# Both stages of the audio-tower kernel (tokeniser and retention, then expert routing and FFN) placed in one engine block

A Trainium2 kernel in raw Bass, reviewed for correctness before it was run.

## The reference

~~~python
import numpy as np
import jax
import jax.numpy as jnp
def _softmax(x, axis=-1):
    return jax.nn.softmax(x, axis=axis)
def _gelu(x):
    return jax.nn.gelu(x, approximate=True)
def _silu(x):
    return jax.nn.silu(x)
def _sigmoid(x):
    return jax.nn.sigmoid(x)
def _layernorm(x, axis=-1, eps=1e-05):
    m = jnp.mean(x, axis=axis, keepdims=True)
    v = jnp.var(x, axis=axis, keepdims=True)
    return (x - m) / jnp.sqrt(v + eps)
def _scatter_add(tgt, idx, src, axis=0):
    return tgt.at[idx].add(src)
def _segment_sum(src, seg, n):
    return jax.ops.segment_sum(src, seg, n)
kernel_name = 'mk_audio_tower_d1_tok_audfeat512_r4_913191'
def setup_inputs(seed: int=0):
    np.random.seed(seed)
    _w = jnp.asarray
    def _rec_inputs():
        import jax
        import jax.numpy as jnp
        _rk = jax.random.key(seed)
        x = -0.000520686 + 1.00062 * jax.random.normal(jax.random.fold_in(_rk, 1), (16, 32, 750), jnp.float32)
        return x
    x = _rec_inputs()
    def _L0_tok_setup():
        import jax, jax.numpy as jnp
        import numpy as np
        ALPHA = 0.1
        def ewma(y, alpha=ALPHA):
            y_t = jnp.swapaxes(y, 0, 1)
            def step(carry, xt):
                c = alpha * xt + (1.0 - alpha) * carry
                return (c, c)
            _, out = jax.lax.scan(step, y_t[0], y_t[1:])
            out = jnp.concatenate([y_t[:1], out], axis=0)
            return jnp.swapaxes(out, 0, 1)
        key = jax.random.key(seed)
        k1, k2, k3, k4, k5 = jax.random.split(key, 5)
        B, C, T, D = (32, 32, 512, 128)
        x = jax.random.normal(k1, (B, C, T), dtype=jnp.float32)
        W_ve = jax.random.normal(k2, (D, C), dtype=jnp.float32) * (1.0 / np.sqrt(C))
        b_ve = jax.random.normal(k3, (D,), dtype=jnp.float32) * 0.01
        W_lin = jax.random.normal(k4, (D, D), dtype=jnp.float32) * (1.0 / np.sqrt(D))
        b_lin = jax.random.normal(k5, (D,), dtype=jnp.float32) * 0.01
        return {'x': x, 'W_ve': W_ve, 'b_ve': b_ve, 'W_lin': W_lin, 'b_lin': b_lin}
    _L0_tok_all = _L0_tok_setup()
    _L0_tok_in = {k: v for k, v in _L0_tok_all.items() if k in ('W_ve', 'b_ve', 'W_lin', 'b_lin')}
    del _L0_tok_all
    def _L0_attn_setup():
        import jax, jax.numpy as jnp
        import numpy as np
        import math
        HEADS = 8
        key = jax.random.key(seed)
        ks = jax.random.split(key, 9)
        B, T, E = (2, 512, 128)
        s = 1.0 / math.sqrt(E)
        return {'x': jax.random.normal(ks[0], (B, T, E), jnp.float32), 'wq': jax.random.normal(ks[1], (E, E), jnp.float32) * s, 'bq': jax.random.normal(ks[2], (E,), jnp.float32) * s, 'wk': jax.random.normal(ks[3], (E, E), jnp.float32) * s, 'bk': jax.random.normal(ks[4], (E,), jnp.float32) * s, 'wv': jax.random.normal(ks[5], (E, E), jnp.float32) * s, 'bv': jax.random.normal(ks[6], (E,), jnp.float32) * s, 'wg': jax.random.normal(ks[7], (E, E), jnp.float32) * s, 'bg': jax.random.normal(ks[8], (E,), jnp.float32) * s}
    _L0_attn_all = _L0_attn_setup()
    _L0_attn_in = {k: v for k, v in _L0_attn_all.items() if k in ('wq', 'bq', 'wk', 'bk', 'wv', 'bv', 'wg', 'bg')}
    del _L0_attn_all
    def _L0_ffn_setup():
        import jax, jax.numpy as jnp
        import numpy as np
        B, T, D = (4, 2048, 128)
        E, F, CAP = (8, 512, 1024)
        key = jax.random.key(seed)
        ks = jax.random.split(key, 6)
        s = 0.02
        return {'x': jax.random.normal(ks[0], (B, T, D), dtype=jnp.float32), 'Wr': jax.random.normal(ks[1], (D, E), dtype=jnp.float32) * s, 'W1': jax.random.normal(ks[2], (E, D, F), dtype=jnp.float32) * s, 'b1': jax.random.normal(ks[3], (E, F), dtype=jnp.float32) * s, 'W2': jax.random.normal(ks[4], (E, F, D), dtype=jnp.float32) * s, 'b2': jax.random.normal(ks[5], (E, D), dtype=jnp.float32) * s}
    _L0_ffn_all = _L0_ffn_setup()
    _L0_ffn_in = {k: v for k, v in _L0_ffn_all.items() if k in ('Wr', 'W1', 'b1', 'W2', 'b2')}
    del _L0_ffn_all
    return {'x': x, 'L0_tok_W_ve': _L0_tok_in['W_ve'], 'L0_tok_b_ve': _L0_tok_in['b_ve'], 'L0_tok_W_lin': _L0_tok_in['W_lin'], 'L0_tok_b_lin': _L0_tok_in['b_lin'], 'L0_attn_wq': _L0_attn_in['wq'], 'L0_attn_bq': _L0_attn_in['bq'], 'L0_attn_wk': _L0_attn_in['wk'], 'L0_attn_bk': _L0_attn_in['bk'], 'L0_attn_wv': _L0_attn_in['wv'], 'L0_attn_bv': _L0_attn_in['bv'], 'L0_attn_wg': _L0_attn_in['wg'], 'L0_attn_bg': _L0_attn_in['bg'], 'L0_ffn_Wr': _L0_ffn_in['Wr'], 'L0_ffn_W1': _L0_ffn_in['W1'], 'L0_ffn_b1': _L0_ffn_in['b1'], 'L0_ffn_W2': _L0_ffn_in['W2'], 'L0_ffn_b2': _L0_ffn_in['b2']}
def reference(x, L0_tok_W_ve, L0_tok_b_ve, L0_tok_W_lin, L0_tok_b_lin, L0_attn_wq, L0_attn_bq, L0_attn_wk, L0_attn_bk, L0_attn_wv, L0_attn_bv, L0_attn_wg, L0_attn_bg, L0_ffn_Wr, L0_ffn_W1, L0_ffn_b1, L0_ffn_W2, L0_ffn_b2):
    import jax
    import jax.numpy as jnp
    def _L0_tok_ref(x, W_ve, b_ve, W_lin, b_lin):
        import jax, jax.numpy as jnp
        import numpy as np
        ALPHA = 0.1
        def ewma(y, alpha=ALPHA):
            y_t = jnp.swapaxes(y, 0, 1)
            def step(carry, xt):
                c = alpha * xt + (1.0 - alpha) * carry
                return (c, c)
            _, out = jax.lax.scan(step, y_t[0], y_t[1:])
            out = jnp.concatenate([y_t[:1], out], axis=0)
            return jnp.swapaxes(out, 0, 1)
        xt = jnp.transpose(x, (0, 2, 1))
        B, T, C = xt.shape
        x_diff = jnp.concatenate([jnp.zeros((B, 1, C), dtype=xt.dtype), xt[:, 1:, :] - xt[:, :-1, :]], axis=1)
        x_emb = jnp.einsum('btc,dc->btd', x_diff, W_ve) + b_ve
        x_lr = ewma(x_emb)
        x_rl = jnp.flip(ewma(jnp.flip(x_emb, axis=1)), axis=1)
        x_smooth = (x_lr + x_rl) * 0.5
        return jnp.einsum('btd,ed->bte', x_smooth, W_lin) + b_lin
    def _L0_attn_ref(x, wq, bq, wk, bk, wv, bv, wg, bg):
        import jax, jax.numpy as jnp
        import numpy as np
        import math
        HEADS = 8
        B, T, E = x.shape
        H = HEADS
        D = E // H
        gammas = 1.0 - 2.0 ** (-5.0 - jnp.arange(H, dtype=jnp.float32))
        q = (x @ wq.T + bq).reshape(B, T, H, D)
        k = (x @ wk.T + bk).reshape(B, T, H, D)
        v = (x @ wv.T + bv).reshape(B, T, H, D)
        idx = jnp.arange(T)
        rel = idx[None, :] - idx[:, None]
        decay = jnp.where(rel[None] >= 0, gammas[:, None, None] ** rel[None].astype(jnp.float32), 0.0)
        scores = jnp.einsum('bihd,bjhd->bhij', q, k) / math.sqrt(D)
        scores = scores * decay[None]
        out = jnp.einsum('bhij,bjhd->bihd', scores, v).reshape(B, T, E)
        gate = jax.nn.silu(x @ wg.T + bg)
        return gate * out
    def _L0_ffn_ref(x, Wr, W1, b1, W2, b2):
        import jax, jax.numpy as jnp
        import numpy as np
        B, T, D = (4, 2048, 128)
        E, F, CAP = (8, 512, 1024)
        Bb, Tt, Dd = x.shape
        N = Bb * Tt
        C = min(CAP, N)
        x_flat = x.reshape(N, Dd)
        logits = x_flat @ Wr
        probs = jax.nn.softmax(logits, axis=0)
        vals, idx = jax.lax.top_k(probs.T, C)
        selected = x_flat[idx]
        h = jax.nn.gelu(jnp.einsum('ecd,edf->ecf', selected, W1) + b1[:, None, :], approximate=False)
        out_e = jnp.einsum('ecf,efd->ecd', h, W2) + b2[:, None, :]
        weighted = vals[..., None] * out_e
        output = jnp.zeros_like(x_flat).at[idx.reshape(-1)].add(weighted.reshape(-1, Dd))
        return output.reshape(Bb, Tt, Dd)
    h = _L0_tok_ref(x, L0_tok_W_ve, L0_tok_b_ve, L0_tok_W_lin, L0_tok_b_lin)
    h = h + _L0_attn_ref(_layernorm(h, axis=-1), L0_attn_wq, L0_attn_bq, L0_attn_wk, L0_attn_bk, L0_attn_wv, L0_attn_bv, L0_attn_wg, L0_attn_bg)
    h = h + _L0_ffn_ref(_layernorm(h, axis=-1), L0_ffn_Wr, L0_ffn_W1, L0_ffn_b1, L0_ffn_W2, L0_ffn_b2)
    return h
_drawn_inputs = setup_inputs
def setup_inputs(seed=0):
    import zlib
    import numpy as np
    out = dict(_drawn_inputs(seed))
    spreads = {}
    factors = {'L0_ffn_Wr': 64.0,
     'L0_ffn_W1': 64.0,
     'L0_ffn_b1': 200.0,
     'L0_ffn_W2': 64.0,
     'L0_ffn_b2': 200.0}
    for name, (base, spread) in spreads.items():
        noise = np.random.default_rng([zlib.crc32(name.encode()), seed]).standard_normal(out[name].shape)
        drawn = base * np.exp(spread * noise) if base else spread * noise
        out[name] = jnp.asarray(drawn.astype(out[name].dtype))
    for name, factor in factors.items():
        out[name] = (out[name] * factor).astype(out[name].dtype)
    return out
~~~

## The kernel before

This version passed the check below.

Parts that the change does not touch are left out, as marked.

~~~python
from contextlib import ExitStack
import numpy as np
import concourse.bass as bass
from concourse import mybir
F32 = mybir.dt.float32
BF16 = mybir.dt.bfloat16
I32 = mybir.dt.int32
U32 = mybir.dt.uint32
ALU = mybir.AluOpType
ACT = mybir.ActivationFunctionType
AX_X = mybir.AxisListType.X
B, CH, T, D = 16, 32, 750, 128
H, DH = 8, 16
C = 125
NC = T // C
HALF = NC // 2
N = B * T
E, F, CAP = 8, 512, 1024
FT = F // 128
G = CAP // 128
TILES = N // C
RUN = 4
RUNS = TILES // RUN
ROW = D + E + 2
MEAN_AT = D + E
RSTD_AT = D + E + 1
ALPHA = 0.1
EPS = 1e-5
ROUNDS = 16
DVE_PART = 500
HOT_PARTS = 3
BIG = 3e38
UNROLL = 4
# ... lines 34 to 40 left out
BANKS = 4
ROW_BUFS = 3
SPLIT = 2 * D + 2 * DH
BLOCKS = 4
PER_BLOCK = B // BLOCKS
SMOOTH_AT = {PER_BLOCK * j - 6: j for j in range(2, BLOCKS)}
NORM_AT = {PER_BLOCK * j - 5: j for j in range(1, BLOCKS)}
VARIANCE_AT = {PER_BLOCK * j - 4: j for j in range(1, BLOCKS)}
POWER_AT = {PER_BLOCK * j - 3: j for j in range(1, BLOCKS)}
SPREAD_AT = {PER_BLOCK * j - 2: j for j in range(1, BLOCKS)}
# ... lines 51 to 75 left out
ORDER = unit_order()
AT = {u: k for k, u in enumerate(ORDER)}
UNITS = sorted({u for u, _ in ORDER if u[0] != "a"})
PAIRS = NC // 2
# ... lines 80 to 83 left out
CONSTS = {}
FIRST = D + CH + 1 + 1 + E + 128 + 128 + 1 + 4 + 128
# ... lines 86 to 103 left out
        "ones": np.ones((128, 128)),
        "mask": ((p[:, None, None] >= i[None, None, :]) * gamma[None, ::DH, None] ** p[:, None, None]).reshape(128, H * C),
        "gate_decay": gamma[:, None] ** (-i[None, :]) / np.sqrt(DH),
        "k_decay": gamma[None, :] ** p[:, None],
        "state_decay": np.where(np.arange(NC - 1)[None, None, :] > 0, gamma[:, None, None] ** C,
                                np.zeros((128, 32, NC - 1))).reshape(128, 32 * (NC - 1)),
        "pair_decay": (head[:, None] % 2 == np.arange(32)[None, :] // DH) * gamma[:, None] ** C,
        "parity": (head[:, None] % 2 == np.arange(2)[None, :]),
        "same_expert": (p[:, None] % E == p[None, :] % E),
        "earlier_row": (p[:, None] % E == p[None, :] % E) & (p[:, None] // E < p[None, :] // E),
        "expert_of": (p[:, None] % E == np.arange(E)[None, :]),
        "k_of": np.broadcast_to(np.arange(1, 4)[None, :], (128, 3)),
        "same_twice": 2.0 * (p[:, None] % E == p[None, :] % E),
        "sign_base": np.broadcast_to(np.array([0, T - DVE_PART, T])[None, :], (128, 3)),
        "partition": p[:, None],
        "half": np.full((128, NC * PER_BLOCK), -0.5),
        "numbers": np.broadcast_to(np.concatenate([
            np.repeat(np.arange(128), RUN), np.repeat(np.arange(G), RUN),
            (np.arange(B)[None, :] * NC + np.arange(NC)[:, None]).reshape(-1)])[None, :],
            (128, (128 + G) * RUN + TILES)),
    }
    at = 0
    cols = []
    for name, a in parts.items():
        CONSTS[name] = (at, a.shape[1])
        at += a.shape[1]
        cols.append(a.astype(np.float32))
    return np.ascontiguousarray(np.concatenate(cols, axis=1))
def program(nc, x, w1, b1, w2, b2, consts, bias_row, out):
    constants()
    rows_dram = nc.dram_tensor("rows_dram", (N, ROW), F32).ap()
    out_rows = out.rearrange("b t d -> (b t) d")
    x_rows = x.rearrange("b c t -> (b c) t")
    out_items = out.rearrange("b (c p) d -> b p c d", p=C)
    row_items = rows_dram.rearrange("(b c p) d -> b p c d", c=NC, p=C)
    with ExitStack() as ctx:
        def sb(name, shape, dt=F32):
            return ctx.enter_context(nc.sbuf_tensor(name, shape, dt))
        def psum(name, shape, dt=F32):
            return ctx.enter_context(nc.psum_tensor(name, shape, dt))
        def sem(name):
            return ctx.enter_context(nc.semaphore(name))
        cst = sb("cst", [128, consts.shape[1]])
        numbers16 = sb("numbers16", [128, (128 + G) * RUN + TILES], BF16)
        def const(name, rows=128):
            at, n = CONSTS[name]
            return cst[0:rows, at:at + n]
        ident = const("ident")
        logits = sb("logits", [C, NC, B * E])
        row_sb = [sb(f"row_sb{k}", [C, NC, ROW]) for k in range(ROW_BUFS)]
        stage1 = ExitStack()
        def s1(name, shape, dt=F32):
            return stage1.enter_context(nc.sbuf_tensor(name, shape, dt))
        we_d = s1("we_d", [D, CH + 1])
        wec_d = s1("wec_d", [D, CH + 1])
        o_rhs = s1("o_rhs", [D, D + E])
        h_w = s1("h_w", [97, D + E])
        a_blk = s1("a_blk", [128, 128])
        a_twice = s1("a_twice", [128, 1])
        b_eps = s1("b_eps", [C, 1])
        w_raw = s1("w_raw", [98, 4, D])
        xin = s1("xin", [128, BLOCKS, T])
        diff = s1("diff", [128, T])
        last_diff = s1("last_diff", [128, 1])
        keep9 = s1("keep9", [128, T])
        fwd = s1("fwd", [128, T])
        bwd = s1("bwd", [128, T])
        smooth = s1("smooth", [128, BLOCKS, T])
        prod = s1("prod", [128, T])
        var_tok = s1("var_tok", [C, NC, PER_BLOCK])
        rstd_tok = s1("rstd_tok", [C, NC, PER_BLOCK])
        root = s1("root", [C, NC * PER_BLOCK])
        root_guess = s1("root_guess", [C, NC * PER_BLOCK])
        root_step = s1("root_step", [C, 2, NC * PER_BLOCK])
        root_table = s1("root_table", [128, 1])
        rstd_wide = s1("rstd_wide", [C, NC, PER_BLOCK, CH])
        s_norm = [s1(f"s_norm{k}", [128, T]) for k in range(2)]
        rstd_rows = [s1(f"rstd_rows{k}", [128, T]) for k in range(2)]
        e_in = [s1(f"e_in{k}", [98, T]) for k in range(PER_BLOCK)]
        r_in = [s1(f"r_in{k}", [97, T]) for k in range(PER_BLOCK)]
        q = [s1(f"q{k}", [D, T]) for k in range(2)]
        q_split = [s1(f"q_split{k}", [D, 2, T]) for k in range(2)]
        k_feat = [s1(f"k_feat{k}", [D, T]) for k in range(2)]
        k_tok = s1("k_tok", [C, NC, D])
        v_split = [s1(f"v_split{k}", [C, NC, SPLIT]) for k in range(2)]
        gate = [s1(f"gate{k}", [D, T]) for k in range(2)]
        prob = [s1(f"prob{k}", [C, H // 2, 2, 2 * C]) for k in range(2)]
        attn = [s1(f"attn{k}", [D, T]) for k in range(2)]
        products = s1("products", [D, 32, NC - 1])
        state = s1("state", [D, 32, NC - 1])
        stats2 = s1("stats2", [C, NC, 6])
        moments2 = s1("moments2", [C, NC, 2])
        def p1(name, shape):
            return stage1.enter_context(nc.psum_tensor(name, shape, F32))
        bank = [p1(f"bank{k}", [128, 512]) for k in range(BANKS)]
        ps_score = p1("ps_score", [128, 4, 512])
        embedding_in = sem("embedding_in")
        consts_in = sem("consts_in")
        x_in = [sem(f"x_in{k}") for k in range(BLOCKS)]
        setup_pe = sem("setup_pe")
        setup_act = sem("setup_act")
        squares_set = sem("squares_set")
        ones_set = sem("ones_set")
        zeros_set = sem("zeros_set")
        diff_done = sem("diff_done")
        fwd_done = sem("fwd_done")
        bwd_done = sem("bwd_done")
        smooth_done = sem("smooth_done")
        rstd1_done = sem("rstd1_done")
        rooted = sem("rooted")
        root_stepped = sem("root_stepped")
        variances_done = sem("variances_done")
        rstd_spread = sem("rstd_spread")
        normed = sem("normed")
        e_loaded = [sem(f"e_loaded{k}") for k in range(PER_BLOCK)]
        r_loaded = [sem(f"r_loaded{k}") for k in range(PER_BLOCK)]
        filled = {u: sem(f"filled_{u}") for u in UNITS}
        read = {u: sem(f"read_{u}") for u in UNITS}
        split_done = sem("split_done")
        valued = sem("valued")
        gated = sem("gated")
        low_scored = sem("low_scored")
        high_scored = sem("high_scored")
        low_masked = sem("low_masked")
        high_copied = sem("high_copied")
        high_masked = sem("high_masked")
        state_done = sem("state_done")
        gate_done = sem("gate_done")
        stats2_done = sem("stats2_done")
        moments2_step = sem("moments2_step")
        rstd2_done = sem("rstd2_done")
        row_done = sem("row_done")
        logits_kept = sem("logits_kept")
        h2_out = [sem(f"h2_out{k}") for k in range(ROW_BUFS)]
        rows_out = [sem(f"rows_out{k}") for k in range(ROW_BUFS)]
        block = nc.Block()
        stage1.enter_context(block)
        def chunk(c):
            return slice(c * C, (c + 1) * C)
        def pair(p):
            return slice(lower(p) * C, (lower(p) + 2) * C)
        def half_of(k):
            return slice(k * HALF * C, (k + 1) * HALF * C)
        def all_steps(step):
            for n in range(-1, B + 2):
                own = n if 0 <= n < B else None
                after = n + 1 if n + 1 < B else None
                before = n - 1 if 1 <= n <= B else None
                last = n - 2 if n >= 2 else None
                step(n, own, after, before, last)
        @block.sync
        def _(sp):
            sp.dma_start(cst[:, 0:FIRST], consts[:, 0:FIRST]).then_inc(embedding_in, 16)
            ident_at = CONSTS["ident"][0]
            sp.dma_start(o_rhs[:, 0:D], consts[:, ident_at:ident_at + D]).then_inc(embedding_in, 16)
            sp.dma_start(cst[:, FIRST:], consts[:, FIRST:]).then_inc(consts_in, 16)
            for at in (0, 64):
                sp.dma_start(w_raw[at + CH + 1:at + CH + 2, :, :].rearrange("p k d -> p (k d)"),
                             bias_row[:, :]).then_inc(consts_in, 16)
            def load(it):
                j, lo, slot = it // PER_BLOCK, it % PER_BLOCK * CH, it % PER_BLOCK
                mine = slice(lo, lo + CH)
                if it < PER_BLOCK:
                    sp.wait_ge(ones_set, 4 * PER_BLOCK)
                sp.wait_ge(smooth_done, j + 1)
                if j:
                    sp.wait_ge(filled["o1"], it - PER_BLOCK + 1)
                for at in (0, 64):
                    sp.dma_start(r_in[slot][at:at + CH, :], smooth[mine, j, :]).then_inc(r_loaded[slot], 16)
                sp.wait_ge(normed, 2 * j + 2)
                sp.wait_ge(read["r1"], j + 1)
                if j:
                    sp.wait_ge(filled["v0"], it - PER_BLOCK + 1)
                    sp.wait_ge(filled["v1"], it - PER_BLOCK + 1)
                for at in (0, 64):
                    sp.dma_start(e_in[slot][at:at + CH, :], s_norm[j % 2][mine, :]).then_inc(e_loaded[slot], 16)
                    if it:
                        sp.dma_start(e_in[slot][at + CH:at + CH + 1, :],
                                     rstd_rows[j % 2][lo:lo + 1, :]).then_inc(e_loaded[slot], 16)
            load(0)
            def step(n, own, after, before, last):
                if n + 2 < B:
                    load(n + 2)
                if last is not None:
                    slot = last % ROW_BUFS
                    sp.wait_ge(row_done, last + 1)
                    sp.dma_start(row_items[last:last + 1].rearrange("a p c d -> (a p) c d"),
                                 row_sb[slot][:, :, :]).then_inc(rows_out[slot], 16)
                if before is not None:
                    slot = before % ROW_BUFS
                    sp.wait_ge(read["o1"], before + 1)
                    sp.dma_start(out_items[before:before + 1].rearrange("a p c d -> (a p) c d"),
                                 row_sb[slot][:, :, 0:D]).then_inc(h2_out[slot], 16)
            all_steps(step)
        @block.tensor
        def _(pe):
            pe.wait_ge(embedding_in, 16 * 2)
            pe.matmul(bank[1][:, 0:CH + 1], const("lin_T"), const("ve"), start=True, stop=True)
            pe.matmul(bank[2][:, 0:E], const("centre"), const("router"), start=True, stop=True).then_inc(setup_pe, 1)
            pe.wait_ge(setup_act, 1)
            pe.matmul(bank[3][:, 0:CH + 1], const("centre"), we_d[:, :], start=True, stop=True).then_inc(setup_pe, 1)
            pe.wait_ge(setup_act, 2)
            centred = wec_d[:, 0:CH].unsqueeze(1).broadcast_to([D, PER_BLOCK, CH])
            for g in range(PER_BLOCK):
                rows = slice(g * CH, (g + 1) * CH)
                pe.matmul(bank[0][rows, 0:128], wec_d[:, 0:CH], centred, start=True, stop=True, skip_group_check=True)
                pe.matmul(bank[0][rows, 128:129], wec_d[:, 0:CH], wec_d[:, CH:CH + 1], start=True, stop=True,
                          skip_group_check=True)
            pe.matmul(bank[2][0:C, 0:1], wec_d[:, CH:CH + 1].broadcast_to([D, C]), wec_d[:, CH:CH + 1],
                      start=True, stop=True).then_inc(setup_pe, 1)
            for at in (0, 64):
                m = pe.matmul(ps_score[at:at + CH + 1, 0, 0:D + E], we_d[:, :], o_rhs[:, :], start=True, stop=True)
            m.then_inc(setup_pe, 1)
            def projection_weights():
                pe.wait_ge(consts_in, 16 * 3)
                for at in (0, 64):
                    m = pe.matmul(ps_score[at:at + CH + 1, 1, :], wec_d[:, :], const("projections"), start=True, stop=True)
                m.then_inc(setup_pe, 1)
            def claim(unit, no):
                at = AT[(unit, no)]
                if at >= BANKS:
                    former, of = ORDER[at - BANKS]
                    if former[0] == "a":
                        pe.wait_ge(gated, pair_no(of, int(former[1])) + 1)
                    else:
                        pe.wait_ge(read[former], of + 1)
                return bank[at % BANKS]
            def scores(it, p):
                no = pair_no(it, p)
                if p == 0:
                    pe.wait_ge(read["k1"], it + 1)
                    pe.wait_ge(split_done, it + 1)
                if no:
                    pe.wait_ge(low_masked, no)
                    pe.wait_ge(high_copied, no)
                for i in range(2):
                    c = lower(p) + i
                    for g in range(4):
                        rows = slice(32 * g, 32 * g + 32)
                        m = pe.matmul(ps_score[0:C, g, i * 2 * C:(i + 1) * 2 * C], k_feat[it % 2][rows, chunk(c)],
                                      q_split[it % 2][rows, :, chunk(c)], start=True, stop=True, skip_group_check=True)
                        if i and g == 1:
                            m.then_inc(low_scored, 1)
                m.then_inc(high_scored, 1)
            def values(it, p):
                no = pair_no(it, p)
                j = VARIANCE_AT.get(it)
                o = claim(f"a{p}", it)
                pe.wait_ge(read["v0" if p else "v1"], it + 1)
                if no == 0:
                    pe.wait_ge(zeros_set, 2)
                if p == 0:
                    pe.wait_ge(state_done, it + 1)
                for i in range(2):
                    c = lower(p) + i
                    if c < NC - 1:
                        for g in range(4):
                            rows = slice(32 * g, 32 * g + 32)
                            pe.matmul(o[rows, chunk(i)], state[rows, :, NC - 2 - c], q[it % 2][rows, chunk(c)],
                                      start=(i == 0), stop=False, skip_group_check=True)
                pe.wait_ge(low_masked, no + 1)
                pe.wait_ge(high_masked, no + 1)
                for i in range(2):
                    c = lower(p) + i
                    for odd in range(2):
                        for g in range(4):
                            rows = slice(32 * g, 32 * g + 32)
                            at = odd * D + 32 * g
                            m = pe.matmul(o[rows, chunk(i)], v_split[it % 2][:, c, at:at + 32],
                                          prob[no % 2][:, g, i, odd * C:(odd + 1) * C],
                                          start=False, stop=bool(odd), skip_group_check=True)
                if j is not None:
# ... lines 376 to 493 left out
            for k in range(7):
                pe.matmul(ps_score[:, 3, :], const("centre"), const("projections"), start=True, stop=True)
        @block.scalar
        def _(act):
            act.dma_start(xin[:, 0, :], x_rows[0:128, :]).then_inc(x_in[0], 16)
# ... lines 499 to 606 left out
            all_steps(step)
        @block.gpsimd
        def _(pool):
            fills = 0
# ... lines 611 to 661 left out
            all_steps(step)
        @block.vector
        def _(dve):
            def bank_of(unit, no):
# ... lines 666 to 825 left out
                if n - 1 in SMOOTH_AT:
                    smooth_sum(SMOOTH_AT[n - 1])
                    norm_stats(last, 0)
                    norm_stats(last, 1)
                if last is not None:
                    norm_moments(last)
                if j:
                    smooth_diff(j)
                if n in SPREAD_AT:
                    norm_rows(SPREAD_AT[n])
                if own is not None:
                    gated_out(own, 0)
                    low_scores(own, 2)
                if last is not None:
                    finish_rows(last)
                if j:
                    smooth_forward(j)
                if n in NORM_AT:
                    norm_products(NORM_AT[n])
                if own is not None:
                    gated_out(own, 1)
                if after is not None:
                    keys(after)
                    low_scores(after, 0)
                if j:
                    smooth_backward(j)
                if before is not None and not j:
                    norm_stats(before, 0)
                    norm_stats(before, 1)
                if own is not None:
                    gated_out(own, 2)
                if n in POWER_AT:
                    spread_rstd(POWER_AT[n])
            all_steps(step)
        stage1.close()
        def s2(name, shape, dt=F32):
            return ctx.enter_context(nc.sbuf_tensor(name, shape, dt))
        lg_rows = s2("lg_rows", [128, T])
        scratch = s2("scratch", [128, T])
        scratch_part = s2("scratch_part", [128, DVE_PART])
        scratch_act = s2("scratch_act", [128, T])
        scratch_act_part = s2("scratch_act_part", [128, T - DVE_PART])
        row_ends = s2("row_ends", [128, 2])
        ends = s2("ends", [1, 2, E])
        ends_all = s2("ends_all", [128, 2, E])
        ends_sel = s2("ends_sel", [128, 2, E])
        top_low = s2("top_low", [128, 2])
        neg_top = s2("neg_top", [128, 1 + E])
        exp_sum = s2("exp_sum", [128, 1])
        exp_sums = s2("exp_sums", [128, E])
        inv_sum = s2("inv_sum", [128, E])
        low = s2("low", [128, 1])
        width = [s2(f"width{k}", [128, 1]) for k in range(2)]
        thresholds = [s2(f"thresholds{k}", [128, 3]) for k in range(2)]
        not_left = s2("not_left", [128, 4])
        counts = s2("counts", [128, 2])
        sign_sums = s2("sign_sums", [128, 2])
        passed = s2("passed", [128, 3])
        n_passed = s2("n_passed", [128, 1])
        sure = s2("sure", [128, T])
        band = s2("band", [128, T])
        offsets = s2("offsets", [128, 2])
        sure_rank = s2("sure_rank", [128, T])
        band_rank = s2("band_rank", [128, T])
        place = s2("place", [128, T])
        place_tok = s2("place_tok", [C, E, TILES], I32)
        block_int = s2("block_int", [C, E, TILES], I32)
        slot_int = s2("slot_int", [C, E, TILES], I32)
        block16 = s2("block16", [C, E, TILES], BF16)
        slot16 = s2("slot16", [C, E, TILES], BF16)
        slot_hot = [s2(f"slot_hot{k}", [C, RUNS, 128, RUN], BF16) for k in range(2)]
        block_hot = s2("block_hot", [C, RUNS, G, RUN], BF16)
        block_val = [s2(f"block_val{k}", [C, RUNS, 2 * G, RUN], BF16) for k in range(2)]
        carrier = s2("carrier", [1, 1])
        idx_tile = s2("idx_tile", [128, G])
        idx = [s2(f"idx{k}", [128, G], U32) for k in range(2)]
        idx_add = [s2(f"idx_add{k}", [128, G], U32) for k in range(2)]
        taken = [s2(f"taken{k}", [128, G, ROW]) for k in range(2)]
        takenN = s2("takenN", [128, G, D])
        takenT = s2("takenT", [D, CAP])
        hidden = s2("hidden", [128, FT, CAP])
        weight_exp = s2("weight_exp", [128, G])
        weight = s2("weight", [128, G])
        y_sum = s2("y_sum", [128, G, D])
        y = [s2(f"y{k}", [128, G, D]) for k in range(2)]
        w1_sb = [s2(f"w1_sb{k}", [D, F]) for k in range(2)]
        w2_sb = [s2(f"w2_sb{k}", [128, FT, D]) for k in range(2)]
        b1_sb = [s2(f"b1_sb{k}", [128, FT]) for k in range(2)]
        b2_sb = [s2(f"b2_sb{k}", [128, D]) for k in range(2)]
        banks = [psum(f"bank2_{k}", [128, 512]) for k in range(8)]
        ps_idx, ps_T, ps_H, ps_slot, ps_Y = banks[0], banks[1:3], banks[3:5], banks[5], banks[6:8]
        turned = sem("turned")
        lg_copied = sem("lg_copied")
        dve_step = sem("dve_step")
        ends_turned = sem("ends_turned")
        ends_done = sem("ends_done")
        ends_spread = sem("ends_spread")
        top_done = sem("top_done")
        exp_done = sem("exp_done")
        exp_sums_done = sem("exp_sums_done")
        sums_spread = sem("sums_spread")
        inverse_done = sem("inverse_done")
        thresholds_set = sem("thresholds_set")
        counted_dve = sem("counted_dve")
        counted_act = sem("counted_act")
        totals_done = sem("totals_done")
        round_step = sem("round_step")
        rows_ranked = sem("rows_ranked")
        offsets_done = sem("offsets_done")
        place_done = sem("place_done")
        place_turned = sem("place_turned")
        split_step = sem("split_step")
        hot_step = sem("hot_step")
        slots_kept = sem("slots_kept")
        hot_done = sem("hot_done")
        idx_ps = sem("idx_ps")
        idx_step = sem("idx_step")
        carried = sem("carried")
        idx_done = sem("idx_done")
        idx_kept = sem("idx_kept")
        taken_in = [[sem(f"taken_in{k}_{half}") for half in range(2)] for k in range(2)]
        taken_normed = sem("taken_normed")
        taken_turned = sem("taken_turned")
        takenT_done = sem("takenT_done")
        hidden_ps = sem("hidden_ps")
        hidden_done = sem("hidden_done")
        half_weights = sem("half_weights")
        half_scaled = sem("half_scaled")
        weight_step = sem("weight_step")
        weight_done = sem("weight_done")
        y_ps = sem("y_ps")
        y_step = sem("y_step")
        y_done = sem("y_done")
        added = [sem(f"added{k}") for k in range(2)]
        weights_in = [sem(f"weights_in{k}") for k in range(2)]
        block = ctx.enter_context(nc.Block())
        def final(it, last):
            return last and it.slot == 1
        def parts(it, last):
            if final(it, last):
                return (0, 4, ps_Y[0]), (4, 6, ps_Y[1]), (6, 8, ps_T[0])
            return (0, 4, ps_Y[0]), (4, 8, ps_Y[1])
        def all_experts(eng, step):
            step(item(0), False)
            step(item(1), False)
            with eng.Fori(1, E // 2 - 1) as i:
                step(Item(i * 2, i, 0), False)
                step(Item(i * 2 + 1, i, 1), False)
            step(item(E - 2), True)
            step(item(E - 1), True)
        @block.sync
        def _(sp):
            def load(it):
                one = bass.ds(it.no, 1)
                got = weights_in[it.slot]
                if not early(it, 2):
                    sp.wait_ge(hidden_done, 8 * (it.no - 1))
                sp.dma_start(w1_sb[it.slot][:, :], w1[one].rearrange("a d f -> (a d) f")).then_inc(got, 16)
                sp.dma_start(b1_sb[it.slot][:, :], b1[one].rearrange("a (p t) -> (a p) t", t=FT)).then_inc(got, 16)
                if not early(it, 2):
                    sp.wait_ge(y_ps, 2 * (it.no - 1))
                sp.dma_start(w2_sb[it.slot][:, :, :], w2[one].rearrange("a (p t) d -> (a p) t d", t=FT)).then_inc(got, 16)
                if not early(it, 2):
                    sp.wait_ge(y_done, 2 * (it.no - 1))
                sp.dma_start(b2_sb[it.slot][:, :], b2[one].broadcast_to([128, D])).then_inc(got, 16)
            load(item(0))
            load(item(1))
            with sp.Fori(1, E // 2) as i:
                load(Item(i * 2, i, 0))
                load(Item(i * 2 + 1, i, 1))
        @block.tensor
        def _(pe):
            def keep_warm(n, to, width=512):
                for k in range(n):
                    pe.matmul(to[:, 0:width], const("centre"), const("projections")[:, 0:width], start=True, stop=True)
            for c in range(NC):
                m = pe.transpose(banks[c // HALF][:, chunk(c % HALF)], logits[:, c, :], ident[0:C, 0:C])
                if c % HALF == HALF - 1:
                    m.then_inc(turned, 1)
            keep_warm(2, banks[7])
            pe.wait_ge(dve_step, 2)
            for k in range(2):
                m = pe.transpose(banks[2][0:1, k * 128:(k + 1) * 128], row_ends[:, k:k + 1], ident)
            m.then_inc(ends_turned, 1)
            pe.wait_ge(ends_done, 2)
            pe.matmul(banks[3][:, 0:2 * E], const("ones")[0:1, :], ends[:, :, :].rearrange("p k e -> p (k e)"),
                      start=True, stop=True).then_inc(ends_spread, 1)
            keep_warm(1, banks[7])
            with pe.Fori(0, ROUNDS // UNROLL) as i:
                for j in range(UNROLL):
                    r = i * UNROLL + j
                    pe.wait_ge(thresholds_set, r + 1)
                    pe.matmul(banks[5][:, 0:3], const("same_expert"), const("sign_base"), start=True, stop=False,
                              skip_group_check=True)
                    keep_warm(5, banks[7], 128)
                    pe.wait_ge(counted_act, r + 1)
                    pe.matmul(banks[5][:, 1:3], const("same_expert"), sign_sums[:, :], start=False, stop=False,
                              skip_group_check=True)
                    pe.wait_ge(counted_dve, r + 1)
                    pe.matmul(banks[5][:, 0:2], const("same_twice"), counts[:, :], start=False, stop=True,
                              skip_group_check=True).then_inc(totals_done, 1)
                    keep_warm(2, banks[7], 128)
            keep_warm(6, banks[7])
            pe.wait_ge(rows_ranked, 1)
            pe.matmul(banks[4][:, 0:1], const("earlier_row"), sure_rank[:, T - 1:T], start=True, stop=True)
            pe.matmul(banks[4][:, 1:2], const("earlier_row"), band_rank[:, T - 1:T], start=True, stop=False,
                      skip_group_check=True)
            pe.matmul(banks[4][:, 1:2], const("same_expert"), sure_rank[:, T - 1:T], start=False, stop=True,
                      skip_group_check=True).then_inc(offsets_done, 1)
            keep_warm(3, banks[3])
            pe.wait_ge(place_done, 1)
            for c in range(NC):
                m = pe.transpose(banks[6 + c // 4][0:C, (c % 4) * 128:(c % 4 + 1) * 128], place[:, chunk(c)], ident)
                if c in (3, NC - 1):
                    m.then_inc(place_turned, 1)
            keep_warm(5, banks[3])
            def index(it):
                pe.wait_ge(idx_done, it.no)
                for t in range(TILES):
                    if t % (TILES // HOT_PARTS) == 0:
                        if early(it, 1) and t:
                            keep_warm(1, banks[3])
                        pe.wait_ge(hot_done, it.no * HOT_PARTS + t // (TILES // HOT_PARTS) + 1)
                    m = pe.matmul(ps_idx[:, 0:2 * G], slot_hot[it.slot][:, t // RUN, :, t % RUN],
                                  block_val[it.slot][:, t // RUN, :, t % RUN],
                                  start=(t == 0), stop=(t == TILES - 1))
                m.then_inc(idx_ps, 1)
            index(item(0))
            keep_warm(4, banks[3])
            pe.wait_ge(exp_sums_done, 1)
            pe.matmul(banks[4][:, 0:E], const("ones"), exp_sums[:, :], start=True, stop=True).then_inc(sums_spread, 1)
            keep_warm(8, banks[3])
            pe.wait_ge(inverse_done, 1)
            def step(it, last):
                def turn(k):
                    pe.wait_ge(taken_normed, it.no * 2 + k + 1)
                    pe.wait_ge(takenT_done, it.no * 2)
                    for g in range(4):
                        m = pe.transpose(ps_T[k][:, g * 128:(g + 1) * 128], takenN[:, 4 * k + g, :], ident)
                    m.then_inc(taken_turned, 1)
                turn(0)
                if not final(it, last):
                    index(Item(it.no + 1, it.pair + it.slot, 1 - it.slot))
                pe.wait_ge(weights_in[it.slot], it.pair * 64 + 64)
                def first_layer(k):
                    pe.wait_ge(takenT_done, it.no * 2 + k + 1)
                    for f in range(FT):
                        u = k * FT + f
                        pe.wait_ge(hidden_done, it.no * 8 + max(u - 1, 0))
                        pe.matmul(ps_H[u % 2][:, :], w1_sb[it.slot][:, f * 128:(f + 1) * 128],
                                  takenT[:, k * 512:(k + 1) * 512], start=True, stop=True).then_inc(hidden_ps, 1)
                def second_layer(lo, hi, ps):
                    pe.wait_ge(hidden_done, it.no * 8 + 4 + lo // 4 * 4)
                    pe.wait_ge(y_done, it.no * 2)
                    for g in range(lo, hi):
                        for f in range(FT):
                            m = pe.matmul(ps[:, (g - lo) * D:(g - lo + 1) * D], hidden[:, f, g * 128:(g + 1) * 128],
                                          w2_sb[it.slot][:, f, :], start=(f == 0), stop=(f == FT - 1),
                                          skip_group_check=True)
                    m.then_inc(y_ps, 1)
                first, *rest = parts(it, last)
                if not early(it, 1):
                    turn(1)
                first_layer(0)
                if early(it, 1):
                    turn(1)
                second_layer(*first)
                first_layer(1)
                for part in rest:
                    second_layer(*part)
            all_experts(pe, step)
        @block.scalar
        def _(act):
            with act.Fori(0, ROUNDS // UNROLL) as i:
# ... lines 1100 to 1158 left out
            all_experts(act, step)
        @block.gpsimd
        def _(pool):
            last_token = pool.to_reg(N - 1)
# ... lines 1163 to 1196 left out
            for k in range(2):
                pool.wait_ge(added[k], E // 2 * 128)
        @block.vector
        def _(dve):
            dve.tensor_copy(numbers16[:, :], const("numbers"))
# ... lines 1202 to 1382 left out
_INS = ["x", "L0_ffn_W1", "L0_ffn_b1", "L0_ffn_W2", "L0_ffn_b2"]
def kernel(**inputs):
# ... lines 1385 to 1397 left out
    for name, a in data.items():
        arrays[f"in_{name}"] = a
        args.append(nc.dram_tensor(f"in_{name}", a.shape, mybir.dt.from_np(a.dtype), kind="ExternalInput").ap())
    args.append(nc.dram_tensor("out", (B, T, D), F32, kind="ExternalOutput").ap())
# ... lines 1402 to 1405 left out
~~~

## The change

The kernel runs in two stages. Stage 1 does smoothing, embedding, retention and router logits; stage 2 does top-k selection, gathers and the expert FFN. The change opens a single `nc.Block()` on the outer `ctx` and registers both stages' engine programs on it, so there is no block boundary between them. Each engine can then go straight from its last stage-1 instruction to its first stage-2 instruction, and the tail of one stage overlaps the head of the other. On-chip memory is still recycled through `stage1.close()`, and cross-engine order rests on the named semaphores.

~~~diff
--- before.py
+++ after.py
@@ -235,10 +235,9 @@
         row_done = sem("row_done")
         logits_kept = sem("logits_kept")
         h2_out = [sem(f"h2_out{k}") for k in range(ROW_BUFS)]
         rows_out = [sem(f"rows_out{k}") for k in range(ROW_BUFS)]
-        block = nc.Block()
-        stage1.enter_context(block)
+        block = ctx.enter_context(nc.Block())
         def chunk(c):
             return slice(c * C, (c + 1) * C)
         def pair(p):
             return slice(lower(p) * C, (lower(p) + 2) * C)
@@ -957,9 +956,8 @@
         y_step = sem("y_step")
         y_done = sem("y_done")
         added = [sem(f"added{k}") for k in range(2)]
         weights_in = [sem(f"weights_in{k}") for k in range(2)]
-        block = ctx.enter_context(nc.Block())
         def final(it, last):
             return last and it.slot == 1
         def parts(it, last):
             if final(it, last):
~~~

## The check

The check is the build for the chip, then a run in the instruction-level simulator with its race detector on. The run must end, and the outputs must be finite and agree with the reference within bounds. The ways it can end:

A. it passes
B. a data race: two accesses to the same memory (SBUF, PSUM or DRAM) that nothing orders, a PSUM bank conflict among them
C. a semaphore race: a wait that different increments can meet, or an increment or clear that is not ordered with a wait and can change what the wait sees
D. deadlock or hang: instructions wait on each other for ever, whether the build finds the cycle, the simulator stops, or the run times out
E. NaN or inf turns up in an output or on the way
F. wrong values: finite, but they differ from the reference by more than the check allows
G. a read of memory that was never written or still holds another tile's data, or an access out of bounds
H. the build refuses the kernel: no space, an operand or instruction that the hardware rules do not allow, or a check of the builder such as low-precision accumulation
I. the chip stops the program with an error

## The review, before the run

**What the block did before.** `stage1.enter_context(block)` was the last entry on `stage1`, so `stage1.close()` left the block first. All five engines joined there, and only then were the stage-1 SBUF and PSUM tensors released. After the change `stage1.close()` only releases addresses at build time. Nothing at that point stops an engine, so every stage-1 to stage-2 dependency now needs an order from elsewhere, such as a semaphore wait.

**`logits` (least trusted).** It lives in `ctx`, is filled item by item in stage 1, and is read in stage 2 by `pe.transpose(banks[c // HALF][:, chunk(c % HALF)], logits[:, c, :], ident[0:C, 0:C])`.
- This is PE's first stage-2 instruction, and no `wait_ge` stands before it.
- PE has no SBUF write port, so another engine wrote `logits`. `logits_kept` exists to announce those writes, but the visible stage-2 tensor code never waits on it.
- Each transpose reads all B*E = 128 columns, including those of item 15.
- Item 15's rows are finished on DVE by `finish_rows(last)` at n = 17, the last step, which is after PE's last projections for that item.
- The seven matmuls into `ps_score[:, 3, :]` that end PE's stage-1 program read only constants. They take time but order nothing.
- Waits made earlier in stage 1 can cover old items through the three-deep `row_sb` ring, but not the last ones.

The read is therefore unordered with the last writes, even if the timing happens to work. If PE arrives first, item 15's columns are also still unwritten.

**PSUM banks 0 and 1.** If the allocator returns the released space, `banks[0]` and `banks[1]` lie over `bank[0]` and `bank[1]`.
- Stage-1 reuse is protected by `claim`, which waits on the unit four places earlier in `ORDER`.
- The final four units have no successor to claim their banks, so nothing in `claim` makes PE wait for their reads.
- The transposes overwrite two of the four banks. An ACT or DVE read of a last unit can be unordered with them, and a same-bank overlap is also a collision, as the Trainium skill's "PSUM — Partial Sum Buffer" states.

**Recycled SBUF.**
- `lg_rows` falls on the early weight tiles (`we_d`, `wec_d`, `o_rhs`, `h_w`, `a_blk`, `w_raw`). Its fill comes after `turned`, which follows PE's stage-1 reads.
- By a size count, `w1_sb` and `w2_sb` start about 142 KB into the region, over `prob[1]` and `attn`. SP has already waited for `row_done` = 16 and `read["o1"]` = 16, so those readers are behind it.
- `numbers16` and `cst` are in `ctx` and are not recycled.
- The hidden ACT and Pool openings may add more unordered pairs.

**DRAM.** Stage-2 gathers of `rows_dram` and accumulates into `out` need the `rows_out` and `h2_out` counts. A block join would not be a documented substitute for DMA completion, and the version before passed, so those waits are presumably in the hidden Pool code.

**Semaphores.** All come from `ctx`, and stage 2 increments only its own names, so no count is raised by both stages. No stage-1 wait depends on a stage-2 increment, so no cycle arises. Counts such as `thresholds_set, r + 1` and `hidden_done, it.no * 8 + ...` are unchanged.

**Shapes, dtypes, capacity.** These are unchanged, and SBUF and PSUM sizes are as before.

**Builder risk.** Each engine decorator is now applied twice to one block. If the builder refuses a second body, the result is H. If it dropped one body, the output would lack a stage. If it appends, which is the natural reading, the missing join is exposed.

**Closing the suspicion.** A pass would need a wait on the last `logits` write between PE's stage-1 tail and the transposes. The visible code has the warm-up matmuls on one side and the transpose loop on the other, with no wait between. The race detector should report the `logits` read or a PSUM bank before any value reaches an output.

Chances: A 4%, B 73%, C 2%, D 2%, E 4%, F 3%, G 5%, H 6%, I 1%.

Forecast: B.

## The result

The version failed with a data race.

~~~text
RaceCondition: Single-core race (core 0)
READ(logits) without proper synchronization with prior op WRITE(logits) which is Activation instruction #278, but this READ is only synchronized with Activation instructions through #277.
Prior Instruction I-4003 : ACT TensorCopy wait:S[row_done]>=14 out=[dt.float32@logits_set+104:[[768, 125], [128, 6], [1, 8]]] in=[dt.float32@row_sb1_set+128:[[828, 125], [138, 6], [1, 8]]]  update:S[logits_kept]++1
Current Instruction I-5241 :  PE Matmult out=[dt.float32@bank2_0_set:[[512, 128], [1, 125]]] in=[dt.float32@cst_set+431:[[3709, 125], [1, 125]], dt.float32@logits_set:[[768, 125], [1, 128]]] start_tensor_calc=True stop_tensor_calc=True is_transpose=True tile_size=(128, 128) tile_position=(0, 0) 
~~~

## The repair

A later version passed the same check. Against the failing version:

~~~diff
--- before.py
+++ after.py
@@ -990,18 +990,19 @@
             load(item(1))
             with sp.Fori(1, E // 2) as i:
                 load(Item(i * 2, i, 0))
                 load(Item(i * 2 + 1, i, 1))
         @block.tensor
         def _(pe):
             def keep_warm(n, to, width=512):
                 for k in range(n):
                     pe.matmul(to[:, 0:width], const("centre"), const("projections")[:, 0:width], start=True, stop=True)
+            pe.wait_ge(logits_kept, B)
             for c in range(NC):
                 m = pe.transpose(banks[c // HALF][:, chunk(c % HALF)], logits[:, c, :], ident[0:C, 0:C])
                 if c % HALF == HALF - 1:
                     m.then_inc(turned, 1)
             keep_warm(2, banks[7])
             pe.wait_ge(dve_step, 2)
             for k in range(2):
                 m = pe.transpose(banks[2][0:1, k * 128:(k + 1) * 128], row_ends[:, k:k + 1], ident)
             m.then_inc(ends_turned, 1)
~~~

## Why

**The fault.** In the earlier version the block was entered last on `stage1`, so `stage1.close()` left the block before stage 2 began. That version passed with no visible wait between stage 1's writes of `logits` and PE's transposes. The change replaces this with `block = ctx.enter_context(nc.Block())` and deletes the second `nc.Block()`. `stage1.close()` then only releases memory while the program is built, and no engine stops there.

PE's first stage-2 work is `pe.transpose(banks[c // HALF][:, chunk(c % HALF)], logits[:, c, :], ident[0:C, 0:C])`. No `wait_ge` stands before it in that body. The seven matmuls that end PE's stage 1 use `const("centre")` and `const("projections")`, so they order nothing.

**Reading the message.**
- The reader is a PE transpose of `logits_set:[[768, 125], [1, 128]]` at offset 0, written to the start of `bank2_0_set`. That is the transpose for c = 0. It reads columns 0 to 127, which is B*E, so it takes in all 16 items.
- The writer is an ACT TensorCopy into `logits_set+104`. The offset gives 104 / E = 104 / 8 = 13, so it is item 13. The rest agrees: it waits for `row_done` >= 14, and it reads `row_sb1`, where 13 % ROW_BUFS = 1, from column 128 = D.
- The write covers columns 104 to 111 of each of the six chunks. The read for c = 0 overlaps it there.
- PE was ordered with ACT only through #277, and the copy is #278. Some earlier wait covered the older items and stopped one instruction short of this one.

Item 13 is 16 − 3, the first of the last three items. In the `ROW_BUFS = 3` ring, refilling a slot for item 15 requires item 12's copy to have finished, and no later refill requires the copies of 13, 14 and 15. The lines that would show which wait gave PE its order with ACT are left out, and the message does not say which instruction #277 is, so whether the ring had a part in it is not shown. Copies of items 14 and 15 issued after #278 are equally unordered, since PE is ordered with ACT only through #277. The message names only the copy of item 13.

**The repair.** It has one line, `pe.wait_ge(logits_kept, B)`, before the transpose loop. The message shows that ACT's copy carries `S[logits_kept]++1`, one per item, so 16 means that every item's columns are written. The increment sits on the copy itself and the wait is on the reading engine, so this is a cure and does not merely silence the check. The repaired version passed with the single block kept. So the single block passes this check once this edge exists.

The wait also carries further. ACT's copy waits on `row_done`, which by its name follows the row work of that item; the line that increments it is left out. PE therefore also comes after what ACT did before that copy, and after what the engine that raises `row_done` did before raising it.

**Not settled.** The runs do not show whether the last reads of `bank[0]` and `bank[1]` were also unordered against the transposes' PSUM writes in the failing version. They show only that no such race is reported after the repair. They also do not show whether PE in fact read too early or merely could have.

## On a chip

Yes, it can do harm: PE and ACT run separate instruction streams joined only by semaphores, and the Trainium skill's "Trainium Architecture — The Big Picture" calls unsynchronised access to the same memory a real hazard. PE could transpose stale bytes in place of the last items' logits, and the experts could then select the wrong tokens with no error raised. Whether the timing would lose the race on a chip is not shown.

## The review in hindsight

The forecast of B was right, and the least-trusted place was the one reported. The deciding step was to take PE's first stage-2 instruction, note that "no `wait_ge` stands before it", and see that `logits_kept` announces those writes yet "the visible stage-2 tensor code never waits on it". The remark that earlier waits can cover old items "but not the last ones" also fits: the tool named item 13, the first of the last three.

There was one imprecision. The review timed the last write by `finish_rows(last)` on DVE. The message shows that the writer of `logits` is an ACT copy out of `row_sb`, issued after `row_done`. The conclusion holds, but the pair of engines to check was PE and ACT.

The second suspicion, the PSUM banks, was neither confirmed nor refuted. The first report names `logits`, and the repaired version passes with no line aimed at the banks. The builder risk is closed: a stage-2 PE instruction reached the simulator, so a second body on the same block was accepted.

## What to carry to other kernels

When a block boundary or other join is removed, list every tensor written before it and read or written after it, and all memory read before it and overwritten after it (recycled SBUF and PSUM included), and find what now orders each pair. Start with each engine's first instruction after the old boundary. The refill waits of a ring of k buffers do not by themselves cover the last k items, so check that the last k trips are covered for the reading engine by some other wait, such as one on the full count. A semaphore that is incremented on the producing write but has no wait on the reading engine is a place to look first, although the order may still come through another engine.
